# A change to a kernel

A Trainium2 kernel in Tile for eight cores. Each change is traced through the code before it is run; then its result is given, and at the end why.

## The inputs

From the reference program:

~~~python
kernel_name = 'mk_prb_d1_jaxref_r4_a5697a'
_drawn_inputs = setup_float32
def setup_float32(seed: int=0):
    np.random.seed(seed)
    _w = jnp.asarray
    def _L0_attn_setup():
        import jax, jax.numpy as jnp
        import numpy as np
        DIM = 256
        B, N = (8, 1024)
        EPS = 1e-06
        key = jax.random.key(0)
        k1, k2, k3, k4 = jax.random.split(key, 4)
        x = jax.random.normal(k1, (B, N, DIM), dtype=jnp.float32)
        s = 1.0 / np.sqrt(DIM)
        W_qkv = jax.random.uniform(k2, (3 * DIM, DIM), jnp.float32, -s, s)
        W_out = jax.random.uniform(k3, (DIM, DIM), jnp.float32, -s, s)
        b_out = jax.random.uniform(k4, (DIM,), jnp.float32, -s, s)
        return {'x': x, 'W_qkv': W_qkv, 'W_out': W_out, 'b_out': b_out}
    _L0_attn_in = _L0_attn_setup()
    def _L0_ffn_setup():
        import jax, jax.numpy as jnp
        import numpy as np
        B, T, C = (2, 128, 256)
        I = 1024
        E = 8
        K = 2
        key = jax.random.key(0)
        ks = jax.random.split(key, 8)
        s = 0.02
        return {'x': jax.random.normal(ks[0], (B, T, C), jnp.float32), 'Wr1': jax.random.normal(ks[1], (C, C // 4), jnp.float32) * s, 'br1': jnp.zeros((C // 4,), jnp.float32), 'Wr2': jax.random.normal(ks[2], (C // 4, E), jnp.float32) * s, 'br2': jnp.zeros((E,), jnp.float32), 'Ws1': jax.random.normal(ks[3], (C, I), jnp.float32) * s, 'bs1': jnp.zeros((I,), jnp.float32), 'Ws2': jax.random.normal(ks[4], (I, C), jnp.float32) * s, 'bs2': jnp.zeros((C,), jnp.float32), 'We1': jax.random.normal(ks[5], (E, C, I), jnp.float32) * s, 'be1': jnp.zeros((E, I), jnp.float32), 'We2': jax.random.normal(ks[6], (E, I, C), jnp.float32) * s, 'be2': jnp.zeros((E, C), jnp.float32)}
    _L0_ffn_in = _L0_ffn_setup()
    _d = {'L0_attn_x': _L0_attn_in['x'], 'L0_attn_W_qkv': _L0_attn_in['W_qkv'], 'L0_attn_W_out': _L0_attn_in['W_out'], 'L0_attn_b_out': _L0_attn_in['b_out'], 'L0_ffn_Wr1': _L0_ffn_in['Wr1'], 'L0_ffn_br1': _L0_ffn_in['br1'], 'L0_ffn_Wr2': _L0_ffn_in['Wr2'], 'L0_ffn_br2': _L0_ffn_in['br2'], 'L0_ffn_Ws1': _L0_ffn_in['Ws1'], 'L0_ffn_bs1': _L0_ffn_in['bs1'], 'L0_ffn_Ws2': _L0_ffn_in['Ws2'], 'L0_ffn_bs2': _L0_ffn_in['bs2'], 'L0_ffn_We1': _L0_ffn_in['We1'], 'L0_ffn_be1': _L0_ffn_in['be1'], 'L0_ffn_We2': _L0_ffn_in['We2'], 'L0_ffn_be2': _L0_ffn_in['be2']}
    _x0 = _d['L0_attn_x']
    _d['L0_attn_x'] = jax.random.normal(jax.random.fold_in(jax.random.key(0), 1), (8, 512, 256), dtype=_x0.dtype)
    del _x0
    return _d
def setup_float32(seed=0):
    import zlib
    import numpy as np
    out = dict(_drawn_inputs(seed))
    spreads = {'L0_ffn_br1': (0.0, 0.1),
     'L0_ffn_br2': (0.0, 0.1),
     'L0_ffn_bs1': (0.0, 0.1),
     'L0_ffn_bs2': (0.0, 0.1),
     'L0_ffn_be1': (0.0, 0.35),
     'L0_ffn_be2': (0.0, 0.1)}
    factors = {'L0_attn_W_qkv': 3.697, 'L0_attn_W_out': 3.624}
    for name, (base, spread) in spreads.items():
        noise = np.random.default_rng([zlib.crc32(name.encode()), seed]).standard_normal(out[name].shape)
        drawn = base * np.exp(spread * noise) if base else spread * noise
        out[name] = jnp.asarray(drawn.astype(out[name].dtype))
    for name, factor in factors.items():
        out[name] = (out[name] * factor).astype(out[name].dtype)
    return out
def setup_inputs():
    return {k: jnp.asarray(v).astype(jnp.bfloat16) for k, v in setup_float32(0).items()}
~~~

## The kernel

This version passes the check below. Lines that stand in the diff are not repeated here, as marked.

~~~python
import concourse.bass as bass
from concourse import mybir
from concourse.masks import make_identity, make_upper_triangular
BF = mybir.dt.bfloat16
F32 = mybir.dt.float32
I32 = mybir.dt.int32
ALU = mybir.AluOpType
ACTF = mybir.ActivationFunctionType
AX = mybir.AxisListType
ET = mybir.EngineType
GROUPS = [list(range(8))]
E = 8
NDENSE = 3
CAPS = [128, 64, 32, 16, 16]
BASE = [0, 128, 192, 224, 240]
SLOTS = 256
def input_shard_spec():
    return {"L0_attn_x": (("core_a", "core_b", "hbm"), None, None)}
def kernel(tc, ins, outs):
    nc = tc.nc
    x = ins["L0_attn_x"]
    out = outs[0]
# ... lines 23 to 28 stand in the diff
        tc.psum_pool(name="pa", bufs=1) as pa,
# ... lines 30 to 59 stand in the diff
        make_upper_triangular(nc, utri[:], val=1.0, diag=False)
        iota = cp.tile([128, 128], F32, name="iota")
        nc.gpsimd.iota(iota[:], pattern=[[1, 128]], base=1, channel_multiplier=0, allow_small_or_imprecise_dtypes=True)
        iota8 = cp.tile([128, 8], F32, name="iota8")
        nc.gpsimd.iota(iota8[:], pattern=[[1, 8]], base=0, channel_multiplier=0, allow_small_or_imprecise_dtypes=True)
        riota = cp.tile([128, 8], F32, name="riota")
        nc.gpsimd.iota(riota[:], pattern=[[-1, 8]], base=7, channel_multiplier=0, allow_small_or_imprecise_dtypes=True)
        onesq = cp.tile([128, 128], BF, name="onesq")
        V.memset(onesq[:], 1.0)
        mhalf = cp.tile([128, 4], F32, name="mhalf")
        V.memset(mhalf[:], -0.5)
        r1T = cp.tile([65, 512], BF, name="r1T")
        V.memset(r1T[64:65, :], 1.0)
        wf = cp.tile([128, 4, 10], BF, name="wf")
        V.memset(wf[:], 1.0)
        mc = cp.tile([128, 5, 8], BF, name="mc")
        V.memset(mc[:, 0, :], 0.0)
        capv = cp.tile([128, 8], F32, name="capv")
# ... lines 78 to 115 stand in the diff
        lg = cp.tile([128, 4, 8], F32, name="lg")
        V.tensor_copy(lg[:], pl[:])
        mx = cp.tile([128, 4, 8], F32, name="mx")
        mi = cp.tile([128, 4, 8], mybir.dt.uint32, name="mi")
        for t in range(4):
            V.max(mx[:, t, :], lg[:, t, :])
        for t in range(4):
            V.max_index(mi[:, t, :], mx[:, t, :], lg[:, t, :])
        mif = cp.tile([128, 4, 2], F32, name="mif")
        V.tensor_copy(mif[:], mi[:, :, 0:2])
        sel = cp.tile([128, 2, 4, 8], F32, name="sel")
        iota8b = iota8[:].unsqueeze(1).to_broadcast([128, 4, 8])
        for j in range(2):
            V.tensor_tensor(sel[:, j], iota8b, mif[:, :, j : j + 1].to_broadcast([128, 4, 8]), ALU.is_equal)
        mb = cp.tile([128, 4, 8], BF, name="mb")
# ... lines 131 to 141 stand in the diff
        V.tensor_reduce(rank[:], cmp_[:], AX.X, ALU.add)
        R = cp.tile([128, 8, 8], F32, name="R")
        V.tensor_tensor(R[:], rank[:].unsqueeze(1).to_broadcast([128, 8, 8]), iota8[:].unsqueeze(2).to_broadcast([128, 8, 8]), ALU.is_equal)
        pe_ = cp.tile([1, 8, 8], F32, name="pe_")
        V.tensor_tensor(pe_[:], R[0:1], iota8[0:1].unsqueeze(1).to_broadcast([1, 8, 8]), ALU.mult)
        perm = cp.tile([1, 8], I32, name="perm")
        with nc.allow_low_precision(reason="small integers"):
            V.tensor_reduce(perm[:], pe_[:], AX.X, ALU.add)
# ... lines 150 to 225 stand in the diff
        nc.scalar.activation(th[:], sm[:], ACTF.Tanh, scale=0.5)
        dn = cp.tile([128, 4, 8], F32, name="dn")
        V.tensor_scalar(dn[:], th[:], -1.0, 1.0, ALU.mult, ALU.add)
        V.reciprocal(dn[:], dn[:])
        ex = cp.tile([128, 4, 8], F32, name="ex")
        V.scalar_tensor_tensor(ex[:], th[:], 1.0, dn[:], ALU.add, ALU.mult)
        sme = cp.tile([128, 4], F32, name="sme")
        V.tensor_reduce(sme[:], ex[:], AX.X, ALU.add)
        V.reciprocal(sme[:], sme[:])
        gd = cp.tile([128, 4], F32, name="gd")
        V.tensor_tensor(gd[:], ex[:, :, 0], ex[:, :, 1], ALU.subtract)
        V.tensor_tensor(gd[:], gd[:], sme[:], ALU.mult)
        tp = cp.tile([128, 4], F32, name="tp")
        nc.scalar.activation(tp[:], gd[:], ACTF.Tanh, scale=0.25)
        p12 = cp.tile([128, 2, 4], F32, name="p12")
        V.tensor_scalar(p12[:, 0], tp[:], 0.5, 0.5, ALU.mult, ALU.add)
        V.tensor_scalar(p12[:, 1], tp[:], -0.5, 0.5, ALU.mult, ALU.add)
        wj = cp.tile([128, 2, 4, 8], F32, name="wj")
        for j in range(2):
            V.tensor_tensor(wj[:, j], sel[:, j], p12[:, j].unsqueeze(2).to_broadcast([128, 4, 8]), ALU.mult)
# ... lines 246 to 258 stand in the diff
        for src, dst in ((w, wR), (posm, pR)):
            for t in range(4):
                V.tensor_tensor(bx[:, t], R[:], src[:, t, :].unsqueeze(1).to_broadcast([128, 8, 8]), ALU.mult)
            V.tensor_reduce(dst[:], bx[:], AX.X, ALU.add)
        ov = cp.tile([128, 4, 8], F32, name="ov")
        wov = cp.tile([128, 4, 8], F32, name="wov")
# ... lines 265 to 271 stand in the diff
        flag = cp.tile([1, 1], I32, name="flag")
        with nc.allow_low_precision(reason="small integers"):
            V.tensor_reduce(flag[:], nS[:], AX.X, ALU.max)
        dsel = cp.tile([128, 4, SLOTS], BF, name="dsel")
        dgat = cp.tile([128, 4, SLOTS], BF, name="dgat")
        for r in range(NDENSE, E):
            c, b = CAPS[r - NDENSE], BASE[r - NDENSE]
            V.tensor_tensor(dsel[:, :, b : b + c], iota[:, 0:c].unsqueeze(1).to_broadcast([128, 4, c]),
# ... lines 280 to 354 stand in the diff
                for i in range(8):
                    mm(yt[:, m, o : o + c], w2[r][:, i, m * 128 : (m + 1) * 128], hs[1][:, i, o : o + c],
# ... lines 357 to 379 stand in the diff
            inc = cc.remote_dma_broadcast_einops(every[:], ob[:], remote_sem=recv, repeat="R p t c -> S p R t c")
            cc.wait_inc(recv, inc, acquire=[every[:]])
        for r in range(8):
            eng = nc.sync if r % 2 == 0 else nc.scalar
            eng.dma_start(out[r].rearrange("(t p) c -> p t c", p=128), every[:, r, :, :])
~~~

## The check

Each version is built for the chip and then run in the instruction-level simulator with its race detector on. The run must end, and the outputs must be finite and agree with the reference within bounds. A version can fail by a data race, a semaphore race, a deadlock, NaN or inf, wrong values, a read of memory that it has not written, or a refusal by the build. The simulator fills memory that was never written with NaN and refuses most reads of bytes that still belong to an earlier tile. Tile gives a tile its slot at its first write; tiles of one tag take their slots in the order in which the code first writes them, while other ready work may be reordered; a deadlock over slots is found when the kernel is built.

## Change 1, to the kernel above

~~~diff
--- before.py
+++ after.py
@@ -23,6 +23,7 @@
     mm = nc.tensor.matmul
     V = nc.vector
     with (
+        tc.manual_schedule(engines={ET.PE, ET.Activation, ET.DVE}),
         tc.sbuf_pool(name="const", bufs=1) as cp,
         tc.sbuf_pool(name="work", bufs=3) as wp,
         tc.psum_pool(name="ph", bufs=3) as ph,
@@ -30,30 +31,25 @@
         tc.psum_pool(name="py", bufs=2) as py,
     ):
         xs = cp.tile([128, 4, 256], BF, name="xs")
-        nc.sync.dma_start(xs[:], x[0].rearrange("(t p) c -> p t c", p=128))
+        xv = x[0].rearrange("(t p) c -> p t c", p=128)
+        nc.sync.dma_start(xs[:, 0:2, :], xv[:, 0:2, :])
+        nc.sync.dma_start(xs[:, 2:4, :], xv[:, 2:4, :])
         wq = cp.tile([128, 6, 256], BF, name="wq")
-        nc.scalar.dma_start(wq[:], ins["L0_attn_W_qkv"].rearrange("(t p) c -> p t c", p=128))
+        nc.sync.dma_start(wq[:], ins["L0_attn_W_qkv"].rearrange("(t p) c -> p t c", p=128))
         wr1 = cp.tile([128, 2, 64], BF, name="wr1")
         nc.sync.dma_start(wr1[:], ins["L0_ffn_Wr1"].rearrange("(k p) j -> p k j", p=128))
-        wr2 = cp.tile([65, 8], BF, name="wr2")
-        nc.gpsimd.dma_start(wr2[0:64, :], ins["L0_ffn_Wr2"][:, :])
-        nc.gpsimd.dma_start(wr2[64:65, :], ins["L0_ffn_br2"][:].unsqueeze(0))
         br1 = cp.tile([64, 1], BF, name="br1")
-        nc.gpsimd.dma_start(br1[:], ins["L0_ffn_br1"][:].unsqueeze(1))
-        wo = cp.tile([128, 2, 256], BF, name="wo")
-        nc.scalar.dma_start(wo[:], ins["L0_attn_W_out"].rearrange("(t p) c -> p t c", p=128))
-        b1 = cp.tile([9, 1024], BF, name="b1")
-        nc.gpsimd.dma_start(b1[0:8, :], ins["L0_ffn_be1"][:, :])
-        nc.gpsimd.dma_start(b1[8:9, :], ins["L0_ffn_bs1"][:].unsqueeze(0))
-        b2 = cp.tile([10, 256], BF, name="b2")
-        nc.gpsimd.dma_start(b2[0:8, :], ins["L0_ffn_be2"][:, :])
-        nc.gpsimd.dma_start(b2[8:9, :], ins["L0_ffn_bs2"][:].unsqueeze(0))
-        nc.gpsimd.dma_start(b2[9:10, :], ins["L0_attn_b_out"][:].unsqueeze(0))
+        nc.sync.dma_start(br1[:], ins["L0_ffn_br1"][:].unsqueeze(1))
         ws1 = cp.tile([128, 2, 1024], BF, name="ws1")
         ws2 = cp.tile([128, 8, 256], BF, name="ws2")
         nc.sync.dma_start(ws1[:], ins["L0_ffn_Ws1"].rearrange("(k p) i -> p k i", p=128))
+        wr2 = cp.tile([65, 8], BF, name="wr2")
+        nc.sync.dma_start(wr2[0:64, :], ins["L0_ffn_Wr2"][:, :])
+        nc.sync.dma_start(wr2[64:65, :], ins["L0_ffn_br2"][:].unsqueeze(0))
         nc.sync.dma_start(ws2[:], ins["L0_ffn_Ws2"].rearrange("(p b) c -> p b c", b=8))
-        nc.scalar.preload_act_table(ACTF.Silu)
+        wo = cp.tile([128, 2, 256], BF, name="wo")
+        nc.sync.dma_start(wo[:], ins["L0_attn_W_out"].rearrange("(t p) c -> p t c", p=128))
+        nc.scalar.preload_act_table(ACTF.Sqrt)
         ident = cp.tile([128, 128], BF, name="ident")
         make_identity(nc, ident[:])
         utri = cp.tile([128, 128], BF, name="utri")
@@ -78,38 +74,92 @@
         V.memset(capv[:], 1e6)
         for r in range(NDENSE, E):
             V.memset(capv[:, r : r + 1], float(CAPS[r - NDENSE]))
+        eps = cp.tile([128, 1], F32, name="eps")
+        V.memset(eps[:], 1e-5)
+        warm = cp.tile([128, 512], BF, name="warm")
+        V.memset(warm[:], 0.0)
+        b1 = cp.tile([9, 1024], BF, name="b1")
+        nc.gpsimd.dma_start(b1[0:8, :], ins["L0_ffn_be1"][:, :])
+        nc.gpsimd.dma_start(b1[8:9, :], ins["L0_ffn_bs1"][:].unsqueeze(0))
+        b2 = cp.tile([10, 256], BF, name="b2")
+        nc.gpsimd.dma_start(b2[0:8, :], ins["L0_ffn_be2"][:, :])
+        nc.gpsimd.dma_start(b2[8:9, :], ins["L0_ffn_bs2"][:].unsqueeze(0))
+        nc.gpsimd.dma_start(b2[9:10, :], ins["L0_attn_b_out"][:].unsqueeze(0))
         wqT = cp.tile([128, 2, 768], BF, name="wqT")
         woT = cp.tile([128, 2, 256], BF, name="woT")
         xT = cp.tile([128, 2, 512], BF, name="xT")
+        wup = py.tile([128, 2, 512], F32, name="wup", tag="y")
+        for i in range(7):
+            mm(wup[:, i % 2, :], warm[:, 0:128], warm[:], start=True, stop=True)
+        ptq = py.tile([128, 2, 1024], BF, name="ptq", tag="y")
         for k in range(2):
-            pt = ph.tile([128, 768], BF, name="pt", tag="h")
             for t in range(6):
-                nc.tensor.transpose(pt[:, t * 128 : (t + 1) * 128], wq[:, t, k * 128 : (k + 1) * 128], ident[:])
-            nc.scalar.copy(wqT[:, k, :], pt[:])
+                nc.tensor.transpose(ptq[:, k, t * 128 : (t + 1) * 128], wq[:, t, k * 128 : (k + 1) * 128], ident[:])
+        for i in range(1):
+            mm(wup[:, i % 2, :], warm[:, 0:128], warm[:], start=True, stop=True)
         xn = cp.tile([128, 4, 256], BF, name="xn")
         st = cp.tile([128, 4, 6], F32, name="st")
         mv = cp.tile([128, 4, 2], F32, name="mv")
         rstd = cp.tile([128, 4], F32, name="rstd")
         for t in range(4):
             V.bn_stats(st[:, t, :], xs[:, t, :])
-        for t in range(4):
             V.bn_aggr(mv[:, t, :], st[:, t, :])
-        V.tensor_scalar(rstd[:], mv[:, :, 1], 1e-5, None, ALU.add)
-        nc.gpsimd.tensor_tensor(rstd[:], rstd[:], mhalf[:], ALU.pow)
+        nc.scalar.activation(rstd[:], mv[:, :, 1], ACTF.Sqrt, bias=eps[:])
+        nc.scalar.preload_act_table(ACTF.Silu)
+        V.reciprocal(rstd[:], rstd[:])
         for t in range(4):
             V.tensor_scalar(xn[:, t, :], xs[:, t, :], mv[:, t, 0:1], rstd[:, t : t + 1], ALU.subtract, ALU.mult)
-        for k in range(2):
-            pt = ph.tile([128, 512], BF, name="pt", tag="h")
-            for t in range(4):
-                nc.tensor.transpose(pt[:, t * 128 : (t + 1) * 128], xn[:, t, k * 128 : (k + 1) * 128], ident[:])
-            if k == 0:
-                V.tensor_copy(xT[:, k, :], pt[:])
+        for h in range(2):
+            pt = ph.tile([128, 2, 256], BF, name="pt", tag="h")
+            for t in range(2):
+                for k in range(2):
+                    nc.tensor.transpose(pt[:, k, t * 128 : (t + 1) * 128], xn[:, 2 * h + t, k * 128 : (k + 1) * 128], ident[:])
+            if h == 0:
+                nc.scalar.copy(xT[:, :, 0:256], pt[:])
             else:
-                nc.scalar.copy(xT[:, k, :], pt[:])
+                V.tensor_copy(xT[:, :, 256:512], pt[:])
+        b1T = cp.tile([128, 8, 9], F32, name="b1T")
+        ptb = pa.tile([128, 8, 16], BF, name="ptb", tag="pl")
+        for i in range(8):
+            nc.tensor.transpose(ptb[:, i, 0:9], b1[:, i::8], ident[0:9, 0:9])
+        nc.scalar.copy(b1T[:], ptb[:, :, 0:9])
         pr = ph.tile([64, 512], F32, name="pr", tag="h")
         for k in range(2):
             mm(pr[:], wr1[:, k, :], xT[:, k, :], start=k == 0, stop=k == 1)
         V.tensor_scalar(r1T[0:64, :], pr[:], br1[:], 0.0, ALU.add, ALU.max)
+        class Dense:
+            def __init__(self, wa, wb, bias, last=True):
+                self.wa, self.wb, self.bias, self.last, self.hts = wa, wb, bias, last, {}
+                self.yp = None
+            def fc1(self, i):
+                hp = ph.tile([128, 512], F32, name="hp", tag="h")
+                for k in range(2):
+                    mm(hp[:], self.wa[:, k, i::8], xT[:, k, :], start=k == 0, stop=k == 1)
+                h = wp.tile([128, 512], BF, name="h")
+                nc.scalar.activation(h[:], hp[:], ACTF.Silu, bias=self.bias(i))
+                self.hts[i] = h
+            def fc2(self, i):
+                if self.yp is None:
+                    self.yp = py.tile([128, 4, 256], F32, name="yp", tag="y")
+                for t in range(4):
+                    mm(self.yp[:, t, :], self.hts[i][:, t * 128 : (t + 1) * 128], self.wb[:, i, :],
+                       start=(i == 0 and t % 2 == 0), stop=(i == 7 and self.last), skip_group_check=True)
+            def steps(self):
+                out = []
+                for i in range(10):
+                    if i < 8:
+                        out.append(lambda i=i: self.fc1(i))
+                    if i >= 2:
+                        out.append(lambda i=i: self.fc2(i - 2))
+                return out
+        acc = cp.tile([128, 4, 256], F32, name="acc")
+        ob = cp.tile([128, 4, 256], BF, name="ob")
+        sh = Dense(ws1, ws2, lambda i: b1T[:, i, 8:9], last=False)
+        S = sh.steps()
+        S[0]()
+        nc.scalar.copy(wqT[:, 0, :], ptq[:, 0, 0:768])
+        S[1]()
+        nc.scalar.copy(wqT[:, 1, :], ptq[:, 1, 0:768])
         pl = pa.tile([128, 4, 8], F32, name="pl", tag="pl")
         for t in range(4):
             mm(pl[:, t, :], r1T[:, t * 128 : (t + 1) * 128], wr2[:], start=True, stop=True)
@@ -131,11 +181,17 @@
         V.tensor_tensor(mb[:], sel[:, 0], sel[:, 1], ALU.add)
         for t in range(4):
             V.tensor_tensor(mc[:, t + 1, :], mc[:, t, :], mb[:, t, :], ALU.add)
+        for j in range(2, 7):
+            S[j]()
         pp = pa.tile([128, 5, 8], F32, name="pp", tag="pl")
         mm(pp[:], onesq[:], mc[:], start=True, stop=False, skip_group_check=True)
         mm(pp[:, 0:4, :], utri[:], mb[:], start=False, stop=True, skip_group_check=True)
+        for j in range(7, 12):
+            S[j]()
+        cnt = cp.tile([128, 5, 8], F32, name="cnt")
+        V.tensor_copy(cnt[:], pp[:])
         key = cp.tile([128, 8], F32, name="key")
-        V.scalar_tensor_tensor(key[:], pp[:, 4, :], 8.0, riota[:], ALU.mult, ALU.add)
+        V.scalar_tensor_tensor(key[:], cnt[:, 4, :], 8.0, riota[:], ALU.mult, ALU.add)
         cmp_ = cp.tile([128, 8, 8], F32, name="cmp_")
         V.tensor_tensor(cmp_[:], key[:].unsqueeze(1).to_broadcast([128, 8, 8]), key[:].unsqueeze(2).to_broadcast([128, 8, 8]), ALU.is_gt)
         rank = cp.tile([128, 8], F32, name="rank")
@@ -150,76 +206,16 @@
         _, er = nc.values_load_multi_w_load_instructions(
             perm[:], engines=(ET.SP,), min_val=0, max_val=7,
             skip_runtime_bounds_check_because="a permutation of 0..7 built from compares")
-        w1 = []
-        w2 = []
-        for r in range(E):
-            a = cp.tile([128, 2, 1024], BF, name=f"w1_{r}")
-            b = cp.tile([128, 8, 256], BF, name=f"w2_{r}")
+        w1 = [cp.tile([128, 2, 1024], BF, name=f"w1_{r}") for r in range(E)]
+        w2 = [cp.tile([128, 8, 256], BF, name=f"w2_{r}") for r in range(E)]
+        for r in (0, 1, 3, 4, 5, 6, 7, 2):
+            a, b = w1[r], w2[r]
             nc.sync.dma_start(a[:], ins["L0_ffn_We1"][bass.ds(er[r], 1), :, :].rearrange("o (k p) i -> p (o k) i", p=128))
             nc.sync.dma_start(b[:], ins["L0_ffn_We2"][bass.ds(er[r], 1), :, :].rearrange("o (p b) c -> p (o b) c", b=8))
-            w1.append(a)
-            w2.append(b)
-        qT = cp.tile([128, 2, 512], BF, name="qT")
-        kk = cp.tile([128, 4, 256], BF, name="kk")
-        vv = cp.tile([128, 4, 256], BF, name="vv")
-        for t in range(4):
-            pq = ph.tile([128, 512], F32, name="pq", tag="h")
-            for k in range(2):
-                mm(pq[:], xT[:, k, t * 128 : (t + 1) * 128], wqT[:, k, 256:768], start=k == 0, stop=k == 1)
-            V.tensor_scalar(kk[:, t, :], pq[:, 0:256], 0.0, 1e-6, ALU.max, ALU.add)
-            nc.scalar.copy(vv[:, t, :], pq[:, 256:512])
-        for m in range(2):
-            pq = ph.tile([128, 512], F32, name="pq", tag="h")
-            for k in range(2):
-                mm(pq[:], wqT[:, k, m * 128 : (m + 1) * 128], xT[:, k, :], start=k == 0, stop=k == 1)
-            V.tensor_scalar(qT[:, m, :], pq[:], 0.0, 1e-6, ALU.max, ALU.add)
-        pt = ph.tile([128, 2, 256], BF, name="pt", tag="h")
-        for k in range(2):
-            for t in range(2):
-                nc.tensor.transpose(pt[:, k, t * 128 : (t + 1) * 128], wo[:, t, k * 128 : (k + 1) * 128], ident[:])
-        nc.scalar.copy(woT[:], pt[:])
-        kvT = cp.tile([128, 2, 256], BF, name="kvT")
-        pk = ph.tile([128, 2, 256], F32, name="pk", tag="h")
-        for m in range(2):
-            for t in range(4):
-                mm(pk[:, m, :], vv[:, t, m * 128 : (m + 1) * 128], kk[:, t, :], start=t == 0, stop=t == 3)
-        nc.scalar.copy(kvT[:], pk[:])
-        ks = cp.tile([128, 2], BF, name="ks")
-        pks = pa.tile([128, 2], F32, name="pks", tag="pl")
-        for m in range(2):
-            for t in range(4):
-                mm(pks[:, m : m + 1], kk[:, t, m * 128 : (m + 1) * 128], onesq[:, 0:1], start=t == 0, stop=t == 3)
-        V.tensor_copy(ks[:], pks[:])
-        mo = cp.tile([128, 2, 256], BF, name="mo")
-        pk = ph.tile([128, 2, 256], F32, name="pk", tag="h")
-        for m in range(2):
-            for k in range(2):
-                mm(pk[:, m, :], kvT[:, k, m * 128 : (m + 1) * 128], woT[:, k, :], start=k == 0, stop=k == 1)
-        nc.scalar.copy(mo[:], pk[:])
-        pd = pa.tile([128, 4], F32, name="pd", tag="pl")
-        for t in range(4):
-            for k in range(2):
-                mm(pd[:, t : t + 1], qT[:, k, t * 128 : (t + 1) * 128], ks[:, k : k + 1], start=k == 0, stop=k == 1)
-        z = cp.tile([128, 4], F32, name="z")
-        V.tensor_scalar(z[:], pd[:], 1e-6, None, ALU.add)
-        V.reciprocal(z[:], z[:])
-        acc = cp.tile([128, 4, 256], F32, name="acc")
-        patt = py.tile([128, 4, 256], F32, name="patt", tag="y")
-        for t in range(4):
-            for k in range(2):
-                mm(patt[:, t, :], qT[:, k, t * 128 : (t + 1) * 128], mo[:, k, :], start=k == 0, stop=k == 1)
-        for t in range(4):
-            V.scalar_tensor_tensor(acc[:, t, :], patt[:, t, :], z[:, t : t + 1], xs[:, t, :], ALU.mult, ALU.add)
-        b1T = cp.tile([128, 8, 9], F32, name="b1T")
-        pt = ph.tile([128, 8, 16], BF, name="pt", tag="h")
-        for i in range(8):
-            nc.tensor.transpose(pt[:, i, 0:9], b1[:, i::8], ident[0:9, 0:9])
-        nc.scalar.copy(b1T[:], pt[:, :, 0:9])
         b1x = cp.tile([128, 8, 8, 8], F32, name="b1x")
         for r in range(E):
             nc.gpsimd.tensor_tensor(b1x[:, r], b1T[:, :, 0:8], R[:, r, :].unsqueeze(1).to_broadcast([128, 8, 8]), ALU.mult)
         b1R = cp.tile([128, 8, 8], F32, name="b1R")
-        V.tensor_reduce(b1R[:], b1x[:], AX.X, ALU.add)
         sm = cp.tile([128, 4, 8], F32, name="sm")
         V.tensor_tensor(sm[:], mx[:], mx[:, :, 0:1].to_broadcast([128, 4, 8]), ALU.subtract)
         th = cp.tile([128, 4, 8], F32, name="th")
@@ -246,13 +242,79 @@
         w = cp.tile([128, 4, 8], F32, name="w")
         V.tensor_tensor(w[:], wj[:, 0], wj[:, 1], ALU.add)
         V.tensor_copy(wf[:, :, 0:8], w[:])
+        for j in range(12, 16):
+            S[j]()
+        pt = ph.tile([128, 2, 256], BF, name="pt", tag="h")
+        for k in range(2):
+            for t in range(2):
+                nc.tensor.transpose(pt[:, k, t * 128 : (t + 1) * 128], wo[:, t, k * 128 : (k + 1) * 128], ident[:])
+        nc.scalar.copy(woT[:], pt[:])
         wT = cp.tile([10, 512], BF, name="wT")
-        pt = ph.tile([10, 512], BF, name="pt", tag="h")
+        pt = pa.tile([10, 512], BF, name="pt", tag="pl")
         for t in range(4):
             nc.tensor.transpose(pt[:, t * 128 : (t + 1) * 128], wf[:, t, :], ident[:])
         V.tensor_copy(wT[:], pt[:])
+        qT = cp.tile([128, 2, 512], BF, name="qT")
+        kk = cp.tile([128, 4, 256], BF, name="kk")
+        vv = cp.tile([128, 4, 256], BF, name="vv")
+        V.tensor_reduce(b1R[:], b1x[:], AX.X, ALU.add)
+        for t in range(4):
+            pq = ph.tile([128, 512], F32, name="pq", tag="h")
+            for k in range(2):
+                mm(pq[:], xT[:, k, t * 128 : (t + 1) * 128], wqT[:, k, 256:768], start=k == 0, stop=k == 1)
+            V.tensor_scalar(kk[:, t, :], pq[:, 0:256], 0.0, 1e-6, ALU.max, ALU.add)
+            nc.scalar.copy(vv[:, t, :], pq[:, 256:512])
+            if t == 1:
+                for tt in range(4):
+                    mm(sh.yp[:, tt, :], wT[:, tt * 128 : (tt + 1) * 128], b2[:], start=False, stop=True, skip_group_check=True)
+        for m in range(2):
+            pq = ph.tile([128, 512], F32, name="pq", tag="h")
+            for k in range(2):
+                mm(pq[:], wqT[:, k, m * 128 : (m + 1) * 128], xT[:, k, :], start=k == 0, stop=k == 1)
+            V.tensor_scalar(qT[:, m, :], pq[:], 0.0, 1e-6, ALU.max, ALU.add)
+        kvT = cp.tile([128, 2, 256], BF, name="kvT")
+        pk = ph.tile([128, 2, 256], F32, name="pk", tag="h")
+        for m in range(2):
+            for t in range(4):
+                mm(pk[:, m, :], vv[:, t, m * 128 : (m + 1) * 128], kk[:, t, :], start=t == 0, stop=t == 3)
+        nc.scalar.copy(kvT[:], pk[:])
+        ks = cp.tile([128, 2], BF, name="ks")
+        pks = pa.tile([128, 2], F32, name="pks", tag="pl")
+        for m in range(2):
+            for t in range(4):
+                mm(pks[:, m : m + 1], kk[:, t, m * 128 : (m + 1) * 128], onesq[:, 0:1], start=t == 0, stop=t == 3)
+        V.tensor_copy(ks[:], pks[:])
+        for t in range(4):
+            V.tensor_tensor(acc[:, t, :], sh.yp[:, t, :], xs[:, t, :], ALU.add)
+        D = [Dense(w1[r], w2[r], lambda i, r=r: b1R[:, r, i : i + 1]) for r in range(NDENSE - 1)]
+        S = D[0].steps()
+        S[0]()
+        S[1]()
+        mo = cp.tile([128, 2, 256], BF, name="mo")
+        pk = ph.tile([128, 2, 256], F32, name="pk", tag="h")
+        for m in range(2):
+            for k in range(2):
+                mm(pk[:, m, :], kvT[:, k, m * 128 : (m + 1) * 128], woT[:, k, :], start=k == 0, stop=k == 1)
+        nc.scalar.copy(mo[:], pk[:])
+        pd = pa.tile([128, 4], F32, name="pd", tag="pl")
+        for t in range(4):
+            for k in range(2):
+                mm(pd[:, t : t + 1], qT[:, k, t * 128 : (t + 1) * 128], ks[:, k : k + 1], start=k == 0, stop=k == 1)
+        z = cp.tile([128, 4], F32, name="z")
+        V.tensor_scalar(z[:], pd[:], 1e-6, None, ALU.add)
+        V.reciprocal(z[:], z[:])
+        S[2]()
+        S[3]()
+        patt = py.tile([128, 4, 256], F32, name="patt", tag="y")
+        for t in range(4):
+            for k in range(2):
+                mm(patt[:, t, :], qT[:, k, t * 128 : (t + 1) * 128], mo[:, k, :], start=k == 0, stop=k == 1)
+        for t in range(4):
+            V.scalar_tensor_tensor(acc[:, t, :], patt[:, t, :], z[:, t : t + 1], acc[:, t, :], ALU.mult, ALU.add)
+        for j in range(4, 10):
+            S[j]()
         posm = cp.tile([128, 4, 8], F32, name="posm")
-        V.scalar_tensor_tensor(posm[:], pp[:, 0:4, :], 1.0, mb[:], ALU.add, ALU.mult)
+        V.scalar_tensor_tensor(posm[:], cnt[:, 0:4, :], 1.0, mb[:], ALU.add, ALU.mult)
         wR = cp.tile([128, 4, 8], F32, name="wR")
         pR = cp.tile([128, 4, 8], F32, name="pR")
         bx = cp.tile([128, 4, 8, 8], F32, name="bx")
@@ -265,7 +327,7 @@
         V.tensor_tensor(ov[:], pR[:], capv[:].unsqueeze(1).to_broadcast([128, 4, 8]), ALU.is_gt)
         V.tensor_tensor(wov[:], ov[:], wR[:], ALU.mult)
         nR = cp.tile([1, 8, 8], F32, name="nR")
-        V.tensor_tensor(nR[:], R[0:1], pp[0:1, 4, :].unsqueeze(1).to_broadcast([1, 8, 8]), ALU.mult)
+        V.tensor_tensor(nR[:], R[0:1], cnt[0:1, 4, :].unsqueeze(1).to_broadcast([1, 8, 8]), ALU.mult)
         nS = cp.tile([1, 8], F32, name="nS")
         V.tensor_reduce(nS[:], nR[:], AX.X, ALU.add)
         V.tensor_tensor(nS[:], nS[:], capv[0:1, :], ALU.is_gt)
@@ -280,75 +342,64 @@
                             pR[:, :, r : r + 1].to_broadcast([128, 4, c]), ALU.is_equal)
             V.tensor_tensor(dgat[:, :, b : b + c], dsel[:, :, b : b + c],
                             wR[:, :, r : r + 1].to_broadcast([128, 4, c]), ALU.mult)
-        ob = cp.tile([128, 4, 256], BF, name="ob")
-        def ffn_dense(wa, wb, bias, after, last_stop=True):
-            yp = py.tile([128, 4, 256], F32, name="yp", tag="y")
-            hts = []
-            def fc1(i):
-                hp = ph.tile([128, 512], F32, name="hp", tag="h")
-                for k in range(2):
-                    mm(hp[:], wa[:, k, i::8], xT[:, k, :], start=k == 0, stop=k == 1)
-                h = wp.tile([128, 512], BF, name="h")
-                nc.scalar.activation(h[:], hp[:], ACTF.Silu, bias=bias(i))
-                hts.append(h)
-            def fc2(i):
-                for t in range(4):
-                    mm(yp[:, t, :], hts[i][:, t * 128 : (t + 1) * 128], wb[:, i, :],
-                       start=(i == 0 and t % 2 == 0), stop=(i == 7 and last_stop), skip_group_check=True)
-            for i in range(8):
-                fc1(i)
-                if i >= 2:
-                    fc2(i - 2)
-            fc2(6)
-            fc2(7)
-            after(yp)
-        def after_shared(yp):
-            for t in range(4):
-                mm(yp[:, t, :], wT[:, t * 128 : (t + 1) * 128], b2[:], start=False, stop=True, skip_group_check=True)
-            for t in range(4):
-                V.tensor_tensor(acc[:, t, :], yp[:, t, :], acc[:, t, :], ALU.add)
-        def ranked(r, gates, dst):
-            def after(yp):
-                for t in range(4):
-                    V.scalar_tensor_tensor(dst[:, t, :], yp[:, t, :], gates[:, t, r : r + 1], acc[:, t, :], ALU.mult, ALU.add)
-            ffn_dense(w1[r], w2[r], lambda i: b1R[:, r, i : i + 1], after)
-        ffn_dense(ws1, ws2, lambda i: b1T[:, i, 8:9], after_shared, last_stop=False)
-        ranked(0, wR, acc)
         gp = ph.tile([128, 2, SLOTS], F32, name="gp", tag="h")
         for m in range(2):
             for t in range(4):
                 mm(gp[:, m, :], xn[:, t, m * 128 : (m + 1) * 128], dsel[:, t, :], start=t == 0, stop=t == 3)
         xg = cp.tile([128, 2, SLOTS], BF, name="xg")
         V.tensor_copy(xg[:], gp[:])
+        for j in range(10, 13):
+            S[j]()
         gps = ph.tile([128, 2, 512], BF, name="gps", tag="h")
         for c in range(2):
             for t in range(4):
                 nc.tensor.transpose(gps[:, c, t * 128 : (t + 1) * 128], dgat[:, t, c * 128 : (c + 1) * 128], ident[:])
         gT = cp.tile([128, 2, 512], BF, name="gT")
         V.tensor_copy(gT[:], gps[:])
-        ranked(1, wR, acc)
-        ranked(2, wR, acc)
+        for j in range(13, 16):
+            S[j]()
+        def add_ranked(yp, r):
+            for t in range(4):
+                V.scalar_tensor_tensor(acc[:, t, :], yp[:, t, :], wR[:, t, r : r + 1], acc[:, t, :], ALU.mult, ALU.add)
+        S = D[1].steps()
+        for j in range(3):
+            S[j]()
+        add_ranked(D[0].yp, 0)
         hs = [cp.tile([128, 8, 128], BF, name=f"hs{b}") for b in range(2)]
         seg = [(0, NDENSE, 0, 128)] + [(1, r, BASE[r - NDENSE] - 128, CAPS[r - NDENSE]) for r in range(NDENSE + 1, E)]
-        for g in range(2):
-            for b in range(2):
-                hp = ph.tile([128, 4, 128], F32, name="hp", tag="h")
-                hb = wp.tile([128, 4, 128], F32, name="hb", tag="hb")
-                for bb, r, o, c in seg:
-                    if bb != b:
-                        continue
-                    for i in range(4):
-                        for k in range(2):
-                            mm(hp[:, i, o : o + c], w1[r][:, k, 4 * g + i :: 8], xg[:, k, b * 128 + o : b * 128 + o + c],
-                               start=k == 0, stop=k == 1)
-                    V.tensor_tensor(hb[:, :, o : o + c], hp[:, :, o : o + c],
-                                    b1R[:, r, 4 * g : 4 * g + 4].unsqueeze(2).to_broadcast([128, 4, c]), ALU.add)
-                nc.scalar.activation(hs[b][:, 4 * g : 4 * g + 4, :], hb[:], ACTF.Silu)
+        def small_fc1(b, g):
+            hp = ph.tile([128, 4, 128], F32, name="hp", tag="h")
+            hb = wp.tile([128, 4, 128], F32, name="hb", tag="hb")
+            for bb, r, o, c in seg:
+                if bb != b:
+                    continue
+                for i in range(4):
+                    for k in range(2):
+                        mm(hp[:, i, o : o + c], w1[r][:, k, 4 * g + i :: 8], xg[:, k, b * 128 + o : b * 128 + o + c],
+                           start=k == 0, stop=k == 1)
+                V.tensor_tensor(hb[:, :, o : o + c], hp[:, :, o : o + c],
+                                b1R[:, r, 4 * g : 4 * g + 4].unsqueeze(2).to_broadcast([128, 4, c]), ALU.add)
+            nc.scalar.activation(hs[b][:, 4 * g : 4 * g + 4, :], hb[:], ACTF.Silu)
         ys = cp.tile([128, 2, 256], BF, name="ys")
+        S[3]()
+        small_fc1(0, 0)
+        S[4]()
+        S[5]()
+        small_fc1(0, 1)
+        S[6]()
+        S[7]()
+        S[8]()
         y0 = pa.tile([128, 256], F32, name="y0", tag="pl")
         for i in range(8):
             mm(y0[:], hs[0][:, i, :], w2[NDENSE][:, i, :], start=i == 0, stop=i == 7)
         V.tensor_copy(ys[:, 0, :], y0[:])
+        S[9]()
+        small_fc1(1, 0)
+        S[10]()
+        S[11]()
+        small_fc1(1, 1)
+        for j in range(12, 16):
+            S[j]()
         yt = ph.tile([128, 2, 128], F32, name="yt", tag="h")
         for bb, r, o, c in seg[1:]:
             for m in range(2):
@@ -357,23 +408,50 @@
                        start=i == 0, stop=i == 7)
         yts = cp.tile([128, 2, 128], BF, name="yts")
         V.tensor_copy(yts[:], yt[:])
-        yq = ph.tile([128, 2, 128], BF, name="yq", tag="h")
-        for m in range(2):
-            nc.tensor.transpose(yq[:, m, :], yts[:, m, :], ident[:])
-        V.tensor_copy(ys[:, 1, :], yq[:])
-        yp = py.tile([128, 4, 256], F32, name="yp", tag="y")
-        for t in range(4):
-            for c in range(2):
-                mm(yp[:, t, :], gT[:, c, t * 128 : (t + 1) * 128], ys[:, c, :], start=c == 0, stop=c == 1)
-        for t in range(4):
-            V.tensor_tensor(acc[:, t, :], yp[:, t, :], acc[:, t, :], ALU.add)
+        add_ranked(D[1].yp, 1)
         ofl = nc.values_load(flag[:], engines=(ET.PE, ET.Activation, ET.DVE, ET.Pool, ET.SP), min_val=0, max_val=1,
                              skip_runtime_bounds_check_because="a maximum of 0/1 compares")
         with tc.If(ofl > 0, preferred_fallthrough_block=False):
             for r in range(NDENSE, E):
-                ranked(r, wov, acc)
-        for t in range(4):
-            V.tensor_copy(ob[:, t, :], acc[:, t, :])
+                dd = Dense(w1[r], w2[r], lambda i, r=r: b1R[:, r, i : i + 1])
+                for f in dd.steps():
+                    f()
+                for t in range(4):
+                    V.scalar_tensor_tensor(acc[:, t, :], dd.yp[:, t, :], wov[:, t, r : r + 1], acc[:, t, :], ALU.mult, ALU.add)
+        r = NDENSE - 1
+        yl = py.tile([128, 4, 256], F32, name="yl", tag="y")
+        hts = {}
+        def last(h, i):
+            if i < 8:
+                hp = ph.tile([128, 256], F32, name="hp", tag="h")
+                for k in range(2):
+                    mm(hp[:], w1[r][:, k, i::8], xT[:, k, h * 256 : (h + 1) * 256], start=k == 0, stop=k == 1)
+                hh = wp.tile([128, 256], BF, name="hh")
+                nc.scalar.activation(hh[:], hp[:], ACTF.Silu, bias=b1R[:, r, i : i + 1])
+                hts[h, i] = hh
+            if i >= 2:
+                for t in range(2):
+                    mm(yl[:, 2 * h + t, :], hts[h, i - 2][:, t * 128 : (t + 1) * 128], w2[r][:, i - 2, :],
+                       start=(i == 2 and t == 0), stop=i == 9, skip_group_check=True)
+        last(0, 0)
+        last(0, 1)
+        yq = pa.tile([128, 2, 128], BF, name="yq", tag="pl")
+        for m in range(2):
+            nc.tensor.transpose(yq[:, m, :], yts[:, m, :], ident[:])
+        V.tensor_copy(ys[:, 1, :], yq[:])
+        last(0, 2)
+        last(0, 3)
+        yp = py.tile([128, 4, 256], F32, name="yp", tag="y")
+        for t in range(4):
+            for c in range(2):
+                mm(yp[:, t, :], gT[:, c, t * 128 : (t + 1) * 128], ys[:, c, :], start=c == 0, stop=c == 1)
+        for t in range(4):
+            V.tensor_tensor(acc[:, t, :], yp[:, t, :], acc[:, t, :], ALU.add)
+        for h in range(2):
+            for i in range(4 if h == 0 else 0, 10):
+                last(h, i)
+            for t in (2 * h, 2 * h + 1):
+                V.scalar_tensor_tensor(ob[:, t, :], yl[:, t, :], wR[:, t, r : r + 1], acc[:, t, :], ALU.mult, ALU.add)
         every = cp.tile([128, 8, 4, 256], BF, name="every")
         with tc.collective(replica_groups=GROUPS, shared_outs=[every[:]], sems=1) as cc:
             (recv,) = cc.sems
~~~

### Trace

1. Hunks in order.
   - `tc.manual_schedule(engines={ET.PE, ET.Activation, ET.DVE})` is added.
   - Loads: `xs` is split in two, most loads move to `nc.sync`, and the `b1`/`b2` loads move later on gpsimd. The first table preload becomes Sqrt.
   - Setup: `eps` and `warm` are new. `wup` and `ptq` use tag "y". `rstd` comes from Sqrt and reciprocal. The `xT` transposes go by token half. `ptb` uses tag "pl".
   - Class `Dense` splits each dense FFN into 16 steps, and the shared FFN starts early.
   - `cnt` copies `pp` to SBUF, and the expert loads get the order 0,1,3,4,5,6,7,2.
   - Attention moves after routing, is interleaved with steps, and adds into `acc` after the shared FFN.
   - `gp`, `gps` and `small_fc1` are interleaved with D[0] and D[1].
   - The overflow `If` moves ahead of rank 2, which becomes `last(h, i)` in token halves and writes `ob` directly.

2. PSUM size. `ph` is 3 × 2 KiB at most (`gps` [128,2,512] BF is 2 KiB). `py` is 2 × 4 KiB: `wup` is 2·512·4 = 4096 bytes and `ptq` is 2·1024·2 = 4096. `pa` is one bank. That gives 3 + 4 + 1 = 8 banks, exactly what is there. Each `ptq[:, k, ...]` starts a bank and uses 768 of 1024 elements, so no transpose crosses one. The space closes.

3. With a fixed order on three engines, can tag "y" deadlock? First writes in code order: `wup` (A), `ptq` (B), `sh.yp`, `D[0].yp`, `patt`, `D[1].yp`, the five `dd.yp`, `yl`, `yp`.
   - The eighth warm-up matmul rewrites `wup` after `ptq`, but before S[3], the first `fc2`. `sh.yp` therefore follows it on PE and takes A.
   - `ptq` is read by the two ACT copies to `wqT`, after S[0] and S[1]. The activations in S[0] and S[1] need `hp` and `b1T`, both earlier.
   - `D[0].yp` is first written at D[0] S[3] and can take B.
   - `patt` then needs A. Its last reader, `V.tensor_tensor(acc[:, t, :], sh.yp[:, t, :], xs[:, t, :], ALU.add)`, stands earlier and waits only on earlier work.
   - `D[1].yp` starts at S[3] of D[1], after both the `patt` reads and `add_ranked(D[0].yp, 0)`. After the `If`, only `yl` and `yp` are live.
   No cycle.

4. Tag "pl", one slot: `ptb`, `pl`, `pp`, `pt` (wT), `pks`, `pd`, `y0`, `yq`. The evacuations are the copy to `b1T`, `lg`, `cnt`, `wT`, `ks`, `z`, `ys[:, 0]` and `ys[:, 1]`. Each stands before the next first write. Would the old late readers of `pp` hold the slot? `posm`, `nR` and `key` all read `cnt` now, so `pp` is free after `V.tensor_copy(cnt[:], pp[:])`. Closed.

5. Step list: i=0 gives f0; i=1 gives f1; i=2 gives f2,g0; i=7 gives f7,g5; i=8,9 give g6,g7. That is 16 entries: f0 f1 f2 g0 f3 g1 f4 g2 f5 g3 f6 g4 f7 g5 g6 g7.
   - The shared calls cover 0, 1, 2–6, 7–11 and 12–15, each once. D[0] covers 0,1; 2; 3; 4–9; 10–12; 13–15. D[1] covers 0–2; 3; 4,5; 6–8; 9; 10,11; 12–15. None is missed.
   - `h` has three buffers: f3 needs h0's slot, and g0, its reader, precedes f3 on PE. f7 needs h4's slot, and g4 is at index 11, before it. One Dense finishes before the next begins.

6. Tag "h" of `ph`, three slots. Each tile has an ACT or DVE reader written right after its matmuls. Could a reader wait on later PE work? `small_fc1` has DVE read `hp`. DVE's preceding item, `add_ranked(D[0].yp, 0)`, needs D[0] S[15], earlier on PE. `kk` on DVE stands behind the `b1R` reduction, which waits for gpsimd's `b1x`. That needs `b1T` and `R`, both earlier. No cycle.

7. Accumulation bits. `fc2` starts at i=0 for t=0 and t=2. Rows of 256 fp32 put t=0,1 in one bank and t=2,3 in the next. The Trainium skill's PSUM page says a first matmul clears the bits of the whole bank, and a later one overwrites where they are clear. So t=1 and t=3 overwrite at i=0, then all add. For `sh`, the `wT` matmuls use `start=False` after S[15], with no start in those banks between. `last` starts at i=2, t=0 for each h: h=0 uses rows 0,1 (bank 0) and h=1 rows 2,3 (bank 1). The step holding `yp` between `last(0, 3)` and `last(0, 4)` writes another slot. Closed.

8. Trips of `last`: i=0,1 only fill `hh`; i=2 fills hh2 and consumes hh0; i=3 fills hh3 after hh0 was consumed at i=2; i=8,9 consume 6,7. Loop h=0 resumes at 4 and h=1 begins at 0. Does `r` change under the closure? `r = NDENSE - 1` follows the `If` loop, and the next `for r` is in the output stores, so r=2 throughout.

9. `rstd`: `nc.scalar.activation(rstd[:], mv[:, :, 1], ACTF.Sqrt, bias=eps[:])` gives sqrt(var+1e-5), and the DVE reciprocal makes the same quantity as the old power −0.5. `eps` is memset earlier as [128,1] fp32. The ScalarE page recommends Sqrt plus the VectorE reciprocal. Silu is preloaded only after the Sqrt. The error is far below the bf16 rounding of `xn`.

10. `xT`: h=0 transposes xn tiles 0,1 into pt[:, k, t·128]; the copy fills columns 0:256 for both k. h=1 does tiles 2,3 into 256:512. All 512 columns are written before `pr`.

11. `ptb`: each transpose writes 9 two-byte elements at a 32-byte stride. The PSUM page says an odd count zeroes the following half-word; that is element 9 of 16, and only 0:9 is read. Closed.

12. Sums. `acc` = shared + xs, then + patt·z, + ranks 0 and 1, + overflow, + small experts, and rank 2 goes into `ob`. These are the old terms in another order. `acc` is written whole before its first read. All four `ob` rows are written, two per h, before the broadcast. DVE instructions have one PSUM tensor each (`yl`, `patt` or `yp`, with SBUF `acc`).

13. Loads and gpsimd. Weight tiles are made for every r, and the order tuple names all eight. SP's register load waits on `perm`, which needs only earlier inputs (`xs`, `wr1`, `br1`, `wr2` and so on). `b1` and `b2` are wholly loaded by the moved DMAs before `ptb` and the `b2` matmuls in code. `mhalf` is now merely unread.

14. The `If` now has work after it. Do `yl` and `yp` depend on tiles made only inside? Their data come from `xT`, `w1[2]`, `w2[2]`, `b1R`, `yts`, `gT` and `ys`, all written outside. Slots freed inside the conditional are used afterwards; the If is scheduled as a unit, with its semaphores generated, so skipping it leaves the slots consistent. `yts` is copied before the If, so no `ph` tile stays open. SBUF growth is small (`warm` 1 KiB, `hh` 1.5 KiB, `cnt`).

15. No fault was found. The riskiest new accesses are the interleaved "y" tiles under a fixed order, closed by the `acc` addition from `sh.yp` standing before `patt`, and by `add_ranked(D[0].yp, 0)` before D[1] S[3]. The remaining doubt is the conditional followed by PSUM reuse. The forecast is a pass.

Verdict before the run: it passes the check (chance of passing: 86 in 100).

### Result

The version passed the check.

## Why change 1 passed

A near version deadlocked:

~~~text
concourse.bass_interp.DeadlockException: Deadlock detected!
Tile pt_457 (needed by I-458, InstMatmult from kernel.py::253) is waiting for a slot of tag 'pl' of pool 'pa' (bufs=1); all of that tag's slots are held by pp_311.
If the tiles on a line above must be live at the same time, raise bufs= for their tag or give some of them another tag.
Core 0, ins I-459, InstMatmult from kernel.py::253 deadlocked waiting for instruction I-458, InstMatmult from kernel.py::253 to start in instruction I-459
Core 0, ins I-460, InstMatmult from kernel.py::253 deadlocked waiting for instruction I-458, InstMatmult from kernel.py::253 to start in instruction I-460
[cut]
~~~

From that version to this one:

~~~diff
--- before.py
+++ after.py
@@ -189,6 +189,8 @@
         for j in range(7, 12):
             S[j]()
+        cnt = cp.tile([128, 5, 8], F32, name="cnt")
+        V.tensor_copy(cnt[:], pp[:])
         key = cp.tile([128, 8], F32, name="key")
-        V.scalar_tensor_tensor(key[:], pp[:, 4, :], 8.0, riota[:], ALU.mult, ALU.add)
+        V.scalar_tensor_tensor(key[:], cnt[:, 4, :], 8.0, riota[:], ALU.mult, ALU.add)
         cmp_ = cp.tile([128, 8, 8], F32, name="cmp_")
         V.tensor_tensor(cmp_[:], key[:].unsqueeze(1).to_broadcast([128, 8, 8]), key[:].unsqueeze(2).to_broadcast([128, 8, 8]), ALU.is_gt)
@@ -313,5 +315,5 @@
             S[j]()
         posm = cp.tile([128, 4, 8], F32, name="posm")
-        V.scalar_tensor_tensor(posm[:], pp[:, 0:4, :], 1.0, mb[:], ALU.add, ALU.mult)
+        V.scalar_tensor_tensor(posm[:], cnt[:, 0:4, :], 1.0, mb[:], ALU.add, ALU.mult)
         wR = cp.tile([128, 4, 8], F32, name="wR")
         pR = cp.tile([128, 4, 8], F32, name="pR")
@@ -326,5 +328,5 @@
         V.tensor_tensor(wov[:], ov[:], wR[:], ALU.mult)
         nR = cp.tile([1, 8, 8], F32, name="nR")
-        V.tensor_tensor(nR[:], R[0:1], pp[0:1, 4, :].unsqueeze(1).to_broadcast([1, 8, 8]), ALU.mult)
+        V.tensor_tensor(nR[:], R[0:1], cnt[0:1, 4, :].unsqueeze(1).to_broadcast([1, 8, 8]), ALU.mult)
         nS = cp.tile([1, 8], F32, name="nS")
         V.tensor_reduce(nS[:], nR[:], AX.X, ALU.add)
~~~

Tag "pl" of `pa` has one slot (`bufs=1`), and the change puts more tiles on it while fixing the order of PE, ACT and DVE. The place most easily broken is `pp`. Its values are still wanted late: `posm` and `nR` are computed after `pt = pa.tile([10, 512], BF, name="pt", tag="pl")`, `pks` and `pd` have used the slot.

`V.tensor_copy(cnt[:], pp[:])` keeps it right. It stands directly before `key`, and `key`, `posm` and `nR` then read `cnt` in SBUF. The copy is the last access to `pp`, and it precedes the `wT` transposes.

The near version read `pp[:, 0:4, :]` in `posm` and `pp[0:1, 4, :]` in `nR`. Its message says that `pt_457`, needed by a matmult, waits for tag 'pl' while `pp_311` holds all its slots. The likely cycle: the transposes wait for `pp` to be released; its release waits for `posm` and `nR` on DVE; these stand behind DVE work such as `V.tensor_copy(wT[:], pt[:])`, which needs those transposes.

In the kernel before the change, `wT`'s `pt` was a `ph` tile, but `pks` and `pd` already stood on tag "pl" ahead of `posm` and `nR`. The late `pp` reads did no harm there because no fixed schedule was imposed: `posm` and `nR` need only earlier results, so they could be issued before those tiles' first writes.

The rule that decides, in line with the message: a slot is reused only after every access to its earlier tile.

On a chip. No chip run of this version is shown, and a pass in the simulator leaves that open.

The trace in hindsight. Step 4 decided it: it asked whether late readers hold the slot and closed that with the `cnt` copy.

The recount agrees: 3 + 4 + 1 = 8 banks, 16 steps per `Dense`, each index called once for `sh`, `D[0]` and `D[1]`.

Step 14 rests partly on a guess about the builder, that an untaken `If` "leaves the slots consistent". The pass settles that the kernel builds and runs in the simulator; whether the overflow arm was taken is not shown. Step 15 names the "y" tiles as the riskiest, where the near version's fault lay on "pl", a risk step 4 had closed. The doubt about PSUM reuse after the conditional is settled for this run.

To carry over. When a fixed engine order is imposed and a tile moves onto a one-slot tag, find the last reader of each earlier tile on that tag and check that it is issued before the next tile's first write, without needing that tile's results.
